# A change to a kernel

A Trainium2 kernel in Tile for eight cores. Each change is traced through the code before it is run; then its result is given, and at the end why.

## The inputs

From the reference program:

~~~python
kernel_name = 'mk_prb_d2_jaxref_r4_7aa8d6'
~~~

The reference program's inputs, by name, type and shape, before any split over the cores:

~~~text
L0_attn_x: bfloat16 [2, 2048, 256]
L0_attn_w_qkv: bfloat16 [256, 768]
L0_attn_w_out: bfloat16 [256, 256]
L0_ffn_w1: bfloat16 [1024, 256]
L0_ffn_b1: bfloat16 [1024]
L0_ffn_w2: bfloat16 [256, 1024]
L0_ffn_b2: bfloat16 [256]
L1_attn_time_mix_k: bfloat16 [256]
L1_attn_time_mix_v: bfloat16 [256]
L1_attn_time_mix_r: bfloat16 [256]
L1_attn_W_k: bfloat16 [256, 256]
L1_attn_W_v: bfloat16 [256, 256]
L1_attn_W_r: bfloat16 [256, 256]
L1_attn_W_o: bfloat16 [256, 256]
L1_attn_time_decay: bfloat16 [256]
L1_attn_time_first: bfloat16 [256]
L1_ffn_router: bfloat16 [256, 8]
L1_ffn_experts_gate: bfloat16 [8, 256, 128]
L1_ffn_experts_up: bfloat16 [8, 256, 128]
L1_ffn_experts_down: bfloat16 [8, 128, 256]
L1_ffn_shared_gate: bfloat16 [256, 256]
L1_ffn_shared_up: bfloat16 [256, 256]
L1_ffn_shared_down: bfloat16 [256, 256]
~~~

## The kernel

This version passes the check below. Parts that the changes do not touch are left out, as marked.

~~~python
import numpy as np
import ml_dtypes
import concourse.bass as bass
import concourse.tile as tile
from concourse import mybir
F32 = mybir.dt.float32
BF = mybir.dt.bfloat16
I32 = mybir.dt.int32
ALU = mybir.AluOpType
ACTF = mybir.ActivationFunctionType
P = 128
NCH = 4
CH = 512
BLK = 128
HB = BLK + 1
SL = 130
GROUPS = [list(range(8))]
NEG = -1.0e30
ONES = float(np.array([1.0, 1.0], ml_dtypes.bfloat16).view(np.float32)[0])
def input_shard_spec():
    return {"L0_attn_x": ("core_a", None, None)}
def _tables():
    T, D = 2048, 16
    inv = 1.0 / (10000.0 ** (np.arange(0, D, 2, dtype=np.float32) / np.float32(D)))
    fr = np.outer(np.arange(T, dtype=np.float32), inv.astype(np.float32)).astype(np.float32)
    cos, sin = np.cos(fr).T, np.sin(fr).T
    c16 = np.repeat(cos, 2, axis=0)
    s16 = np.repeat(sin, 2, axis=0).copy()
    s16[0::2] *= -1.0
    tq = np.tile(np.concatenate([c16, s16], 0), (4, 1))
    tc_ = np.tile(c16, (8, 1))
    ts_ = np.tile(s16, (8, 1))
    return [np.ascontiguousarray(a).astype(ml_dtypes.bfloat16) for a in (tq, tc_, ts_)]
class CountedPE:
    def __init__(self, eng):
        self.eng, self.cols = eng, 0.0
    def matmul(self, out, lhsT, rhs, **kw):
        part = lhsT.partition_size() / 128.0 if out.partition_size() > 32 else 0.25
        self.cols += part * out.free_size()
        return self.eng.matmul(out, lhsT=lhsT, rhs=rhs, **kw)
    def transpose(self, out, src, ident):
        self.cols += out.free_size()
        return self.eng.transpose(out, src, ident)
def kernel(tc, ins, outs):
    nc = tc.nc
    out = outs[0]
    V, S, G, SY = nc.vector, nc.scalar, nc.gpsimd, nc.sync
    PE = CountedPE(nc.tensor)
# ... lines 49 to 62 left out
    with ctx:
        cp = ctx.enter_context(tc.sbuf_pool(name="const", bufs=1))
        wk = ctx.enter_context(tc.sbuf_pool(name="work", bufs=2))
        pp = ctx.enter_context(tc.sbuf_pool(name="probs", bufs=5))
        ps_s = ctx.enter_context(tc.psum_pool(name="ps_s", bufs=2))
        ps_pv = ctx.enter_context(tc.psum_pool(name="ps_pv", bufs=1))
        ps_mm = ctx.enter_context(tc.psum_pool(name="ps_mm", bufs=3))
        def mm_tile():
            return ps_mm.tile([P, 512], F32, name="mm")
        def tr_tile():
            t = ps_mm.tile([P, 1024], BF, name="trp", tag="mm")
            return t
        ET = mybir.EngineType
        ctx.enter_context(tc.manual_schedule(engines={ET.PE, ET.Activation, ET.DVE, ET.Pool, ET.SP}))
        def after(inst, dep):
            tc.add_manual_dep(inst.ins if hasattr(inst, "ins") else inst, (dep.ins if hasattr(dep, "ins") else dep).name,
                              mybir.DependencyInfo(mybir.DependencyClass.Sync, mybir.DependencyReason.DATA), reason="order")
        xo = cp.tile([P, 4, 256], BF, name="xo")
        for c in range(4):
            (SY if c == 0 else G).dma_start(out=xo[:, c, :], in_=x[bass.ds(j * BLK + CH * c, BLK), :])
        cst = cp.tile([P, 3 * P], BF, name="cst")
        SY.dma_start(out=cst[:], in_=cst_d[:, :])
        ident, causal, onesm = cst[:, 0:P], cst[:, P:2 * P], cst[:, 2 * P:3 * P]
        wqkv = ins["L0_attn_w_qkv"]
        wraw = cp.tile([P, 2, 3, 64], BF, name="wraw")
        for s in range(3):
            S.dma_start(out=wraw[:, :, s, :], in_=wqkv.rearrange("(k p) c -> p k c", p=P)[:, :, bass.ds(j * 64 + 256 * s, 64)])
        tq = cp.tile([P, 2048], BF, name="tq")
        tcos = cp.tile([P, 2048], BF, name="tcos")
        tsin = cp.tile([P, 2048], BF, name="tsin")
        def rope_load(c):
            for d, t in ((tq_d, tq), (tc_d, tcos), (ts_d, tsin)):
                SY.dma_start(out=t[:, CH * c:CH * (c + 1)], in_=d[:, CH * c:CH * (c + 1)])
        rope_load(0)
        w1n = cp.tile([P, 8, 256], BF, name="w1n")
        def mid_loads(dep):
            after(SY.dma_start(out=w1n[:], in_=ins["L0_ffn_w1"].rearrange("(n p) d -> p n d", p=P)), dep)
            rope_load(1)
        w2n = cp.tile([P, 2, 1024], BF, name="w2n")
        xh = cp.tile([4, 256], BF, name="xh")
        hm = cp.tile([P, 4], F32, name="hm")
        vecb = cp.tile([P, 24], BF, name="vecb")
        vec = cp.tile([P, 24], F32, name="vec")
        wn = cp.tile([P, 4, 2, 256], BF, name="wn")
        wout = cp.tile([P, 4, 256], BF, name="wout")
        gate = cp.tile([P, 2, 8, P], BF, name="gate")
        up = cp.tile([P, 2, 8, P], BF, name="up")
        down = cp.tile([P, 8, 256], BF, name="down")
        sgu = cp.tile([P, 2, 2, 256], BF, name="sgu")
        sdown = cp.tile([P, 2, 256], BF, name="sdown")
        rout = cp.tile([P, 2, 8], BF, name="rout")
        rout32 = cp.tile([P, 2, 8], F32, name="rout32")
# ... lines 115 to 117 left out
        def mid2_loads(dep):
# ... lines 119 to 123 left out
            for i, n in enumerate(("W_k", "W_v", "W_r", "W_o")):
                SY.dma_start(out=wn[:, i, :, :], in_=ins["L1_attn_" + n].rearrange("(n p) d -> p n d", p=P))
            SY.dma_start(out=xh[0:1, :], in_=x[bass.ds((j * BLK + 2047) % 2048, 1), :])
            for c in range(1, 4):
                SY.dma_start(out=xh[c:c + 1, :], in_=x[bass.ds(j * BLK + (CH * c - 1), 1), :])
            for hh in range(4):
                SY.dma_start(out=wout[32 * hh:32 * hh + 16, :, :],
                             in_=ins["L0_attn_w_out"].rearrange("(g r) c -> r g c", r=64)[16 * hh:16 * hh + 16, :, :])
            rope_load(2)
        def late_loads(dep):
            after(SY.dma_start(out=hm[:], in_=hm_d[bass.ds(pid, 1), :, :].rearrange("a p f -> (a p) f")), dep)
            SY.dma_start(out=rout[:], in_=ins["L1_ffn_router"].rearrange("(k p) e -> p k e", p=P))
            for t, n in ((gate, "experts_gate"), (up, "experts_up")):
                for k in range(2):
                    SY.dma_start(out=t[:, k, :, :], in_=ins["L1_ffn_" + n][:, k * P:(k + 1) * P, :].rearrange("e p d -> p e d"))
            SY.dma_start(out=down[:], in_=ins["L1_ffn_experts_down"].rearrange("e p d -> p e d"))
            for i, n in enumerate(("shared_gate", "shared_up")):
                SY.dma_start(out=sgu[:, i, :, :], in_=ins["L1_ffn_" + n].rearrange("(k p) d -> p k d", p=P))
            SY.dma_start(out=sdown[:], in_=ins["L1_ffn_shared_down"].rearrange("(k p) d -> p k d", p=P))
            rope_load(3)
        def rsqrt(vin, shape, pool, nm):
            y = pool.tile(shape, F32, name=nm + "y")
            V.tensor_scalar(y[:], vin, 1e-5, None, op0=ALU.add)
            G.tensor_tensor(y[:], y[:], neg_half[:], op=ALU.pow)
            return y
        wqk = cp.tile([P, 2, 3, 4, 32], BF, name="wqk")
        def wqk_prep():
            for k in range(2):
                q4 = wraw[:, k, 0, :].rearrange("p (h d) -> p h d", d=16)
                k4 = wraw[:, k, 1, :].rearrange("p (h d) -> p h d", d=16)
                for dst, lo, src, sw in ((0, 0, q4, 0), (0, 16, q4, 1), (1, 0, k4, 0), (1, 16, k4, 0), (2, 0, k4, 1), (2, 16, k4, 1)):
                    o = wqk[:, k, dst, :, lo:lo + 16]
                    if sw:
                        G.tensor_copy(o[:, :, 0:16:2], src[:, :, 1:16:2])
                        V.tensor_copy(o[:, :, 1:16:2], src[:, :, 0:16:2])
                    else:
                        (V if lo == 0 else G).tensor_copy(o, src)
        qT = cp.tile([P, 2048], BF, name="qT")
        kTz = [cp.tile([P, 2048], BF, name=f"kT{i}") for i in range(2)]
        half_mask = cp.tile([P, 2], F32, name="half_mask")
        head_ones = cp.tile([P, 4], BF, name="head_ones")
        head_mask = cp.tile([P, 4], F32, name="head_mask")
        nrm = cp.tile([P, 4], F32, name="nrm")
        obuf = cp.tile([P, 3 * CH], BF, name="obuf")
        vv = cp.tile([P, 16, 4, 32], BF, name="vv")
        xs = [cp.tile([P, 2, P], BF, name=f"xs{c}") for c in range(4)]
        xg = [cp.tile([P, 8, 2, P], BF, name=f"xg{c}") for c in range(4)]
        xlast = cp.tile([P, 40, 2], BF, name="xlast")
        eps = cp.tile([P, 1], F32, name="eps")
        V.memset(eps[:], 1e-5)
        neg_half = cp.tile([P, 2], F32, name="neg_half")
        V.memset(neg_half[:], -0.5)
        def ownln(c0, c1, between=None):
            n_ = c1 - c0
            st = wk.tile([P, n_, 6], F32, name=f"st{c0}", bufs=1)
            mv = wk.tile([P, n_, 2], F32, name=f"mv{c0}", bufs=1)
# ... lines 180 to 183 left out
            rs = wk.tile([P, n_], F32, name=f"rs{c0}", bufs=1)
            S.activation(rs[:], mv[:, :, 1], ACTF.Sqrt, bias=eps[:])
            if between is not None:
                between()
            V.reciprocal(rs[:], rs[:])
            xn = wk.tile([P, n_, 256], BF, name=f"xn{c0}", bufs=1)
            for n in range(n_):
                V.tensor_scalar(xn[:, n, :], xo[:, c0 + n, :], mv[:, n, 0:1], rs[:, n:n + 1], op0=ALU.subtract, op1=ALU.mult)
            for n in range(n_):
                tp = tr_tile()
                for m in range(2):
                    PE.transpose(tp[:, m * P:(m + 1) * P], xn[:, n, m * P:(m + 1) * P], ident)
                last = S.copy(xs[c0 + n][:], tp[:, 0:256].rearrange("p (m t) -> p m t", m=2))
            return last
        def xgather(c):
            with tc.collective(replica_groups=GROUPS, shared_outs=[xg[c][:]], sems=1) as cc:
                (sem,) = cc.sems
                inc = cc.remote_dma_broadcast_einops(xg[c][:], xs[c][:], remote_sem=sem, repeat="R p k t -> S p R k t")
                cc.wait_inc(sem, inc, acquire=[xg[c][:]])
        def xlast_copy(c):
            return G.tensor_copy(xlast[:, 8 + 8 * c:16 + 8 * c, :], xg[c][:, :, :, P - 1])
        def prep(c):
            tcols = slice(CH * c, CH * (c + 1))
            def xr(k):
                return xg[c][:, bass.ds(grp * 4, 4), k, :]
            def proj(w):
                pt = mm_tile()
                for k in range(2):
                    PE.matmul(pt[:], lhsT=wqk[:, k, w, :, :].rearrange("p h d -> p (h d)"), rhs=xr(k), start=(k == 0), stop=(k == 1))
                return pt
            V.tensor_tensor(qT[:, tcols], proj(0)[:], tq[:, tcols], op=ALU.mult)
            yield 1
            ka = wk.tile([P, CH], BF, name="ka", bufs=1)
            V.tensor_tensor(ka[:], proj(1)[:], tcos[:, tcols], op=ALU.mult)
            yield 1
            kb = wk.tile([P, CH], BF, name="kb", bufs=1)
            V.tensor_tensor(kb[:], proj(2)[:], tsin[:, tcols], op=ALU.mult)
            V.tensor_tensor(ka[:], ka[:], kb[:], op=ALU.add)
            for i in range(2):
                V.tensor_scalar(kTz[i][:, tcols], ka[:], half_mask[:, i:i + 1], None, op0=ALU.mult)
            yield 1
            pv = mm_tile()
            for n in range(4):
                for k in range(2):
                    PE.matmul(pv[:, n * 64:(n + 1) * 64], lhsT=xg[c][:, bass.ds(grp * 4 + n, 1), k, :].rearrange("p a t -> p (a t)"), rhs=wraw[:, k, 2, :],
                              start=(k == 0), stop=(k == 1))
            V.tensor_copy(vv[:, 4 * c:4 * c + 4, :, 0:16], pv[:, 0:256].rearrange("p (n h d) -> p n h d", n=4, h=4))
            yield 1
            sqq = wk.tile([P, 2, CH], BF, name="sqq")
            G.tensor_tensor(sqq[:, 0, :], qT[:, tcols], qT[:, tcols], op=ALU.mult)
            G.tensor_tensor(sqq[:, 1, :], ka[:], ka[:], op=ALU.mult)
            yield 4
            pv = mm_tile()
            for i in range(2):
                for n in range(4):
                    PE.matmul(pv[:, 16 * i + 4 * n:16 * i + 4 * n + 4], lhsT=sqq[:, i, n * P:(n + 1) * P], rhs=head_ones[:],
                              start=True, stop=True, skip_group_check=True)
            V.tensor_reduce(nrm[:, c:c + 1], pv[:, 0:32], axis=mybir.AxisListType.X, op=ALU.max)
            yield 1
        osend = [cp.tile([P, 8, SL], BF, name=f"osend{i}") for i in range(2)]
        ohalo = cp.tile([P, 1], BF, name="ohalo")
        V.memset(ohalo[:], 0.0)
        recvs = [cp.tile([P, 8, SL], BF, name=f"recv{i}") for i in range(3)]
        pvts = {}
        def qk(c, kb, hp):
            r = kb - 4 * c
            qs = 128 * r if r > 0 else 0
            n = 512 - qs
            sc = ps_s.tile([P, 2, 512], F32, name="sc")
            for h2 in range(2):
                rows = slice(64 * h2, 64 * h2 + 64)
                PE.matmul(sc[:, h2, 0:n], lhsT=kTz[hp][rows, kb * P:(kb + 1) * P],
                          rhs=qT[rows, CH * c + qs:CH * (c + 1)], start=True, stop=(r < 0), skip_group_check=True)
            if r >= 0:
                for h2 in range(2):
                    PE.matmul(sc[:, h2, 0:P], lhsT=ident, rhs=causal, start=False, stop=True, skip_group_check=True)
            pr = pp.tile([P, 2, 512], BF, name="pr")
            S.activation(pr[:, :, 0:n], sc[:, :, 0:n], ACTF.Exp, scale=0.25)
            return pr
        def pv_mm(c, kb, prs):
            r = kb - 4 * c
            qs = 128 * r if r > 0 else 0
            n = 512 - qs
            if kb == 0:
                pvts[c] = ps_pv.tile([P, 512], F32, name="pvt")
            pvt = pvts[c]
            for hp in range(2):
                for h2 in range(2):
                    h = hp + 2 * h2
                    PE.matmul(pvt[32 * h:32 * h + 32, qs:512], lhsT=vv[:, kb, h, :], rhs=prs[hp][:, h2, 0:n],
                              start=(kb == 0), stop=(kb == 4 * c + 3), skip_group_check=True)
        safe = {}
        def normalise(pvt, dst):
            ot = wk.tile([P, 16, 32], F32, name="ot", bufs=1)
            V.transpose(ot[:].rearrange("p b r -> p (b r)"), pvt[:])
            rc = wk.tile([P, 16], F32, name="rc")
            V.reciprocal(rc[:], ot[:, :, 16])
            yield 1
            V.tensor_tensor(on[:, :, 0:16], ot[:, :, 0:16], rc[:].unsqueeze(2).to_broadcast([P, 16, 16]), op=ALU.mult)
            V.transpose(dst, on[:].rearrange("p b r -> p (b r)"))
        def norm(c):
            slot = 2 * CH * (c % 2)
            yield from normalise(pvts[c], obuf[:, slot:slot + CH])
            yield 1
            os_ = osend[c % 2]
            own = os_[:, bass.ds(grp * 4, 4), :]
            off = safe[c // 2] * -CH + slot if c % 2 else slot
            ob = obuf[:, bass.ds(off, CH)] if c % 2 else obuf[:, slot:slot + CH]
            V.tensor_copy(own[:, :, 1:HB], ob.rearrange("p (s t) -> p s t", s=4))
            E = S.copy if c == 3 else V.tensor_copy
            E(own[:, 1:4, 0:1], ob.rearrange("p (s t) -> p s t", s=4)[:, 0:3, P - 1:P])
            E(own[:, 0:1, 0:1], ohalo[:].unsqueeze(1))
            if c < 3:
                V.tensor_copy(ohalo[:], obuf[:, bass.ds(off + 511, 1)] if c % 2 else obuf[:, slot + 511:slot + 512])
            rv = recvs[c % 3]
            with tc.collective(replica_groups=GROUPS, shared_outs=[rv[:]], sems=1) as cc:
                (sem,) = cc.sems
                inc = cc.remote_dma_broadcast_einops(rv[:], os_[:], remote_sem=sem, rearrange="R p S t -> S p R t")
                cc.wait_inc(sem, inc, acquire=[rv[:]])
            yield 1
        def guard_flag(pair):
            ind = wk.tile([P, 1], BF, name="ind")
            mx = wk.tile([P, 1], F32, name="gmx")
            V.tensor_reduce(mx[:], nrm[:, 0:2 * pair + 2], axis=mybir.AxisListType.X, op=ALU.max)
            V.tensor_scalar(ind[:], mx[:], 240.0, None, op0=ALU.is_gt)
            pt = mm_tile()
            PE.matmul(pt[0:1, 0:1], lhsT=ind[:], rhs=head_sum[:], start=True, stop=True)
            fl = wk.tile([1, 1], I32, name="fl")
            V.tensor_scalar(fl[:], pt[0:1, 0:1], 1.0, None, op0=ALU.min)
            safe[pair] = fl
        def safe_attention(pair):
            pr = xg[0][:].rearrange("p a k t -> p (a k) t")
            prT = xg[1][:].rearrange("p a k t -> p (a k) t")
            qm = prT[:, 4:8, :]
            blk = lambda b: bass.ds(b * P, P)
            with tc.For_i(0, 8) as i:
                g = i + 8 * pair
                def scores(kb, diag):
                    t = ps_s.tile([P, 2, 512], F32, name="sc")
                    for h in range(4):
                        PE.matmul(t[:, 0, h * P:(h + 1) * P], lhsT=qm[:, h, :], rhs=kTz[h % 2][:, blk(kb)],
                                  start=True, stop=not diag, skip_group_check=True)
                        if diag:
                            PE.matmul(t[:, 0, h * P:(h + 1) * P], lhsT=causal, rhs=ident, start=False, stop=True, skip_group_check=True)
                    return t[:, 0, :].rearrange("p (h k) -> p h k", h=4)
                for h in range(4):
                    V.tensor_scalar(qm[:, h, :], qT[:, blk(g)], head_mask[:, h:h + 1], None, op0=ALU.mult)
                m = wk.tile([P, 4], F32, name="rowmax")
                V.tensor_reduce(m[:], scores(g, True), axis=mybir.AxisListType.X, op=ALU.max)
                with tc.For_i(0, g) as kb:
                    m2 = wk.tile([P, 4], F32, name="rowmax2")
                    V.tensor_reduce(m2[:], scores(kb, False), axis=mybir.AxisListType.X, op=ALU.max)
                    V.tensor_tensor(m[:], m[:], m2[:], op=ALU.max)
                V.tensor_scalar(m[:], m[:], -0.25, None, op0=ALU.mult)
                po = ps_pv.tile([P, 512], F32, name="pvt") if pair else mm_tile()
                PE.matmul(po[:, 0:P], lhsT=wz[:, 0:P], rhs=wz[:, 0:P], start=True, stop=False, skip_group_check=True)
                def block(kb, diag):
                    t = scores(kb, diag)
                    for h in range(4):
                        S.activation(pr[:, h, :], t[:, h, :], ACTF.Exp, scale=0.25, bias=m[:, h:h + 1])
                    tp = ps_s.tile([P, 2, 1024], BF, name="trs", tag="sc")
                    for h in range(4):
                        PE.transpose(tp[:, 0, h * P:(h + 1) * P], pr[:, h, :], ident)
                    V.tensor_copy(prT[:, 0:4, :].rearrange("p h t -> p (h t)"), tp[:, 0, 0:512])
                    vb = prT[:, 8, :].rearrange("p (h d) -> p h d", h=4)
                    V.tensor_copy(vb, vv[:, bass.ds(kb, 1), :, :].rearrange("p a h d -> p (a h) d"))
                    for h in range(4):
                        PE.matmul(po[32 * h:32 * h + 32, 0:P], lhsT=vb[:, h, :], rhs=prT[:, h, :],
                                  start=False, stop=diag, skip_group_check=True)
                with tc.For_i(0, g) as kb:
                    block(kb, False)
                block(g, True)
                ot = wk.tile([P, 16, 32], F32, name="ot", bufs=1)
                V.transpose(ot[:, 0:4, :].rearrange("p b r -> p (b r)"), po[:, 0:P])
                rc = wk.tile([P, 16], F32, name="rc")
                V.reciprocal(rc[:, 0:4], ot[:, 0:4, 16])
                V.tensor_tensor(on[:, 0:4, 0:16], ot[:, 0:4, 0:16], rc[:, 0:4].unsqueeze(2).to_broadcast([P, 4, 16]), op=ALU.mult)
                V.transpose(obuf[:, blk(i)], on[:, 0:4, :].rearrange("p b r -> p (b r)"))
        def guard(pair):
            safe[pair] = nc.values_load(safe[pair][0:1, 0:1], engines=[ET.PE, ET.Activation, ET.DVE, ET.Pool, ET.SP], min_val=0, max_val=1)
            with tc.If(safe[pair] > 0, preferred_fallthrough_block=True):
                safe_attention(pair)
        w1T = cp.tile([P, 2, 1024], BF, name="w1T")
        w2T = cp.tile([P, 8, 256], BF, name="w2T")
        hg = wk.tile([P, 8, 2, 2 * HB], BF, name="hg", bufs=1)
        al1 = cp.tile([P, 8], F32, name="al1")
        wAB = cp.tile([P, 3, 2, 2, 256], BF, name="wAB")
        woT = cp.tile([P, 2, 256], BF, name="woT")
        woc = cp.tile([P, 4, 256], BF, name="woc")
        fb = cp.tile([P, 2, 4, HB], F32, name="fb")
        fbc = cp.tile([P, 2, 4, HB], F32, name="fbc")
        wdec_rep = cp.tile([P, 2, P], F32, name="wdec_rep")
        w128 = cp.tile([P, 2, 4], F32, name="w128")
        wcum = cp.tile([P, 2, P], F32, name="wcum")
        uwc = cp.tile([P, 8], F32, name="uwc")
        on = cp.tile([P, 16, 32], BF, name="on")
        tree = fbc[:].rearrange("p n c t -> p (n c t)")
        sg2 = fb[:].rearrange("p n c t -> p (n c t)").bitcast(BF)[:, 0:2048].rearrange("p (n d) -> p n d", n=2)
        al2 = cp.tile([P, 2], F32, name="al2")
        om = cp.tile([P, 6], F32, name="om")
        rsum = cp.tile([P, 4], F32, name="rsum")
        fbb = cp.tile([P, 2, 4, HB], BF, name="fbb")
        def memsets():
# ... lines 387 to 396 left out
            for i in range(2):
                for h in range(4):
                    G.memset(half_mask[32 * h:32 * h + 32, i:i + 1], float(h % 2 == i))
            G.memset(on[:, :, 16:32], 0.0)
        def memsets2():
            dep = G.memset(zz[:], 0.0)
            G.memset(pcar[:], NEG)
            G.memset(qcar[:], 0.0)
            for i in range(2):
                G.memset(qls[i][:, :, 0:1], 0.0)
                G.memset(qas[i][:, :, 0:1], 1.0)
            return dep
        sg1 = hg[:].rearrange("p m h t -> p (m h t)")[:, 0:2048].rearrange("p (n d) -> p n d", n=8)
        def abs_mean(dst, w, sign, n, size):
            G.tensor_tensor(w[:], w[:], sign, op=ALU.mult)
            yield 1
            half = size // 2
            t = tree[:, 0:n * half].rearrange("p (n d) -> p n d", n=n)
            G.tensor_tensor(t, w[:, :, 0:half], w[:, :, half:size], op=ALU.add)
            yield 1
            while half > 1:
                half //= 2
                G.tensor_tensor(t[:, :, 0:half], t[:, :, 0:half], t[:, :, half:2 * half], op=ALU.add)
            G.tensor_scalar(dst[:].unsqueeze(2), t[:, :, 0:1], 1.0 / size, None, op0=ALU.mult)
        def wprep():
            for m in range(2):
                tp = tr_tile()
                for n in range(8):
                    PE.transpose(tp[:, n * P:(n + 1) * P], sg1[:, n, m * P:(m + 1) * P], ident)
                V.tensor_copy(w1T[:, m, :], tp[:])
                yield 1
            for n in range(2):
                S.activation(sg2[:, n, :], w2n[:, n, :], ACTF.Sign)
                yield 1
            for n in range(2):
                tp = tr_tile()
                for kk in range(8):
                    PE.transpose(tp[:, kk * P:(kk + 1) * P], sg2[:, n, kk * P:(kk + 1) * P], ident)
# ... lines 435 to 461 left out
        ident32 = cp.tile([P, P], F32, name="ident32")
        def consts2():
            G.tensor_copy(ident32[:], ident)
            G.tensor_copy(rout32[:], rout[:])
            G.tensor_scalar(sdown[:], sdown[:], 0.5, None, op0=ALU.mult)
        def consts():
            G.tensor_copy(vec[:, 0:20], vecb[:, 0:20])
            for m in range(2):
                G.tensor_scalar(wdec_rep[:, m, :], zz[:], wdec[:, m:m + 1], None, op0=ALU.add)
            G.tensor_scalar(w128[:], wdec_rep[:, :, 0:4], 128.0, None, op0=ALU.mult)
            uw = wk.tile([P, 2], F32, name="uw", bufs=1)
            G.tensor_tensor(uw[:], wdec, ufirst, op=ALU.add)
            G.tensor_scalar(uwc[:, 0:2], uw[:], 30.0, None, op0=ALU.add)
            G.tensor_scalar(uwc[:, 2:4], uw[:], -30.0, None, op0=ALU.add)
            G.tensor_scalar(uwc[:, 4:6], uw[:], -0.5, None, op0=ALU.mult)
            G.tensor_scalar(uwc[:, 6:8], wdec, -1.0, None, op0=ALU.mult)
            G.tensor_scalar(om[:], vec[:, 10:16], -1.0, 1.0, op0=ALU.mult, op1=ALU.add)
# ... lines 479 to 491 left out
        xno = wk.tile([P, 2, 4, HB], BF, name="xno", bufs=1)
        xoT = wk.tile([P, 2, 4, HB], BF, name="xoT", bufs=1)
        def ffn_hidden(m):
            if True:
                ph = ps_s.tile([P, 2, 512], F32, name="sc")
                for half in range(2):
                    for k in range(2):
                        PE.matmul(ph[:, half, 0:2 * HB], lhsT=w1T[:, k, m * P:(m + 1) * P],
                                  rhs=xno[:, k, 2 * half:2 * half + 2, :].rearrange("p c t -> p (c t)"), start=(k == 0), stop=(k == 1))
                S.activation(hg[:, m, :, :], ph[:, :, 0:2 * HB], ACTF.Gelu, bias=b1[:, m:m + 1], scale=al1[:, m:m + 1])
        def ffn_out():
            for half in range(2):
                for n in range(2):
                    pf = mm_tile()
                    for k in range(8):
                        PE.matmul(pf[:, 0:2 * HB], lhsT=w2T[:, k, n * P:(n + 1) * P], rhs=hg[:, k, half, :], start=(k == 0), stop=(k == 7))
# ... lines 508 to 511 left out
                    yield 1
                pm = mm_tile()
                for n in range(2):
                    PE.matmul(pm[:, 0:2 * HB], lhsT=onesm, rhs=fbb[:, n, 2 * half:2 * half + 2, :].rearrange("p c t -> p (c t)"), start=(n == 0), stop=(n == 1))
# ... lines 516 to 520 left out
        pcar = cp.tile([P, 2, 1], F32, name="pcar")
        qcar = cp.tile([P, 2, 1], F32, name="qcar")
        zz = cp.tile([P, P], F32, name="zz")
        qls = [cp.tile([P, 2, P + 1], F32, name=f"ql{i}") for i in range(2)]
        qas = [cp.tile([P, 2, P + 1], F32, name=f"qa{i}") for i in range(2)]
        def exchange(src, shape, nm):
            dst = wk.tile([P, 8] + shape, F32, name=nm)
            with tc.collective(replica_groups=GROUPS, shared_outs=[dst[:]], sems=1) as cc:
                (sem,) = cc.sems
                inc = cc.remote_dma_broadcast_einops(dst[:], src[:], remote_sem=sem, repeat="R p f -> S p R f")
                cc.wait_inc(sem, inc, acquire=[dst[:]])
            return dst
        def piece(c):
            rv = recvs[c % 3]
            ql, qa = qls[c % 2], qas[c % 2]
            def mm_tile():
                return ps_mm.tile([P, 512], F32, name="mm")[:]
            own = [rv[:, bass.ds(grp * 4 + r, 1), :].rearrange("p a t -> p (a t)") for r in range(4)]
            pa = mm_tile()
            for n in range(2):
                for r in range(4):
                    PE.matmul(pa[:, n * 256:n * 256 + HB], lhsT=woc[:, r, n * P:(n + 1) * P], rhs=own[r][:, 0:HB], start=(r == 0), stop=(r == 3))
            xc = wk.tile([P, 2, HB], F32, name="xc")
            V.tensor_tensor(xc[:], pa.rearrange("p (n t) -> p n t", n=2)[:, :, 0:HB], fbc[:, :, c, :], op=ALU.add)
            sq = wk.tile([P, 2, HB], BF, name="sq")
            V.tensor_tensor(sq[:], xc[:], xc[:], op=ALU.mult)
            yield 2
            pvr = mm_tile()
            for n in range(2):
                PE.matmul(pvr[:, 0:1], lhsT=sq[:, n, 1:HB], rhs=onesm[:, 0:1], start=(n == 0), stop=(n == 1))
            for n in range(2):
                PE.matmul(pvr[:, 1:2], lhsT=sq[:, n, 0:1].to_broadcast([P, P]), rhs=onesm[:, 0:1], start=(n == 0), stop=(n == 1))
            rs = rsqrt(pvr[:, 0:2], [P, 2], wk, "l1")
            rsh = wk.tile([P, 2], BF, name="rsh")
            G.tensor_copy(rsh[:, 0:1], rs[:, 0:1])
            G.tensor_tensor(rsh[:, 1:2], rs[:, 0:1], rsh[:, 0:1], op=ALU.subtract)
            yield 3
            prs = mm_tile()
            for i in range(2):
                PE.matmul(prs[:, 0:P], lhsT=rsh[:, i:i + 1].to_broadcast([P, P]), rhs=ident, start=(i == 0), stop=(i == 1))
            rsb = prs[:, 0:P].unsqueeze(1).to_broadcast([P, 2, P])
            xb = wk.tile([P, 2, HB], BF, name="xn1b")
            V.tensor_tensor(xb[:, :, 1:HB], xc[:, :, 1:HB], rsb, op=ALU.mult)
            if c == 0:
                V.tensor_scalar(xb[:, :, 0], xc[:, :, 0], rs[:, 1:2], hm[:, 0:1], op0=ALU.mult, op1=ALU.mult)
            else:
                V.tensor_scalar(xb[:, :, 0], xc[:, :, 0], rs[:, 1:2], None, op0=ALU.mult)
            xnf = wk.tile([P, 2, P], F32, name="xn1f")
            V.tensor_tensor(xnf[:], xc[:, :, 1:HB], rsb, op=ALU.mult)
            yield 2
            pkv = mm_tile()
            for i in range(3):
                if i == 2:
                    pr3 = mm_tile()
                for e in range(2):
                    o = pr3[:, e * P:(e + 1) * P] if i == 2 else pkv[:, (2 * i + e) * P:(2 * i + e + 1) * P]
                    first = True
                    for m in range(2):
                        for ab in range(2):
                            PE.matmul(o, lhsT=wAB[:, i, ab, m, e * P:(e + 1) * P],
                                      rhs=xb[:, m, (1 - ab):(1 - ab) + P], start=first, stop=(m == 1 and ab == 1))
                            first = False
                if i == 0:
                    yield 1
                if i == 1:
                    kv = wk.tile([P, 2, 2, P], F32, name="kv")
                    V.tensor_copy(kv[:].rearrange("p a e t -> p (a e t)"), pkv)
                    kk, v_ = kv[:, 0], kv[:, 1]
                    pl = wk.tile([P, 2, P + 1], F32, name="pl")
                    for m in range(2):
                        V.tensor_tensor_scan(pl[:, m, 1:], wdec_rep[:, m, :], kk[:, m, :], NEG, op0=ALU.add, op1=ALU.max)
                    pe_ = wk.tile([P, 2], F32, name="pend")
                    V.tensor_copy(pe_[:], pl[:, :, P])
                    pall = exchange(pe_, [2], "pall")
                    yield 1, "P"
            for m in range(2):
                PE.matmul(pr3[:, 256:264], lhsT=xnf[:, m, :], rhs=rout32[:, m, :], start=(m == 0), stop=(m == 1))
            rt = wk.tile([P, 2, P], F32, name="rt")
            S.activation(rt[:], pr3[:, 0:256].rearrange("p (e t) -> p e t", e=2), ACTF.Tanh, scale=0.5)
            lg = wk.tile([P, 8], F32, name="lg")
            V.tensor_copy(lg[:], pr3[:, 256:264])
            kw = wk.tile([P, 2, P], F32, name="kw", bufs=1)
            for m in range(2):
                V.tensor_scalar(kw[:, m, :], kk[:, m, :], uwc[:, 6 + m:7 + m], None, op0=ALU.add)
            acts = wk.tile([P, 10, P], BF, name="acts")
            def gu(g, which):
                units = list(range(4 * g, min(4 * g + 4, 10)))
                pt = mm_tile()
                for ui, u in enumerate(units):
                    for k in range(2):
                        lt = (gate, up)[which][:, k, u, :] if u < 8 else sgu[:, which, k, (u - 8) * P:(u - 7) * P]
                        PE.matmul(pt[:, ui * P:(ui + 1) * P], lhsT=lt, rhs=xb[:, k, 1:HB], start=(k == 0), stop=(k == 1))
                return pt
            def gate_act(g, pg):
                w = 512 if g < 2 else 256
                th = wk.tile([P, 512], BF, name="th")
                S.activation(th[:, 0:w], pg[:, 0:w], ACTF.Tanh, scale=0.5)
                s1 = wk.tile([P, 512], BF, name="s1")
                V.scalar_tensor_tensor(s1[:, 0:w], th[:, 0:w], 1.0, pg[:, 0:w], op0=ALU.add, op1=ALU.mult)
                return s1
            def up_act(g, s1, pu):
                w = 512 if g < 2 else 256
                units = list(range(4 * g, min(4 * g + 4, 10)))
                V.tensor_tensor(acts[:, units[0]:units[0] + len(units), :].rearrange("p e t -> p (e t)"), s1[:, 0:w], pu[:, 0:w], op=ALU.mult)
            yield 1
            t8 = wk.tile([P, 8], F32, name="t8")
            V.max(t8[:], lg[:])
            nm = wk.tile([P, 1], F32, name="nm")
            V.tensor_scalar(nm[:], t8[:, 0:1], -1.0, None, op0=ALU.mult)
            pg = gu(0, 0)
            yield 1
            ex = wk.tile([P, 8], F32, name="ex")
            sm = wk.tile([P, 1], F32, name="sm")
            S.activation(ex[:], lg[:], ACTF.Exp, bias=nm[:], accum_out=sm[:])
            s1 = gate_act(0, pg)
            pu = gu(0, 1)
            yield 1
            chain = wk.tile([P, 2, 5], F32, name="pchain")
            V.tensor_copy(chain[:, :, 0:1], pcar[:])
            for m in range(2):
                V.tensor_tensor_scan(chain[:, m, 1:5], w128[:, m, :], pall[:, bass.ds(grp * 4, 4), m], chain[:, m, 0:1], op0=ALU.add, op1=ALU.max)
            V.tensor_copy(pl[:, :, 0:1], chain[:, :, bass.ds(j, 1)])
            for m in range(2):
                V.scalar_tensor_tensor(pl[:, m, 1:P], wcum[:, m, 0:P - 1], pl[:, m, 0:1], pl[:, m, 1:P], op0=ALU.add, op1=ALU.max)
            d2 = wk.tile([P, 2, P], F32, name="d2", bufs=1)
            V.tensor_tensor(d2[:], pl[:, :, 0:P], kw[:], op=ALU.subtract)
            ee = wk.tile([P, 3, 2, P], F32, name="ee")
# ... lines 648 to 654 left out
            yield 2
            S.activation(ee[:, 0], ee[:, 0], ACTF.Exp)
            S.activation(ee[:, 1], ee[:, 1], ACTF.Exp, scale=-1.0)
            for m in range(2):
                S.activation(th1[:, m, :], th1[:, m, :], ACTF.Tanh, scale=0.5, bias=uwc[:, 4 + m:5 + m])
            up_act(0, s1, pu)
            pg = gu(1, 0)
            yield 2, "S"
            snv = wk.tile([P, 2, P], F32, name="snv", bufs=1)
# ... lines 664 to 667 left out
            qe = wk.tile([P, 4], F32, name="qe")
# ... lines 669 to 676 left out
            gg = wk.tile([P, 2, P], F32, name="gg")
# ... lines 678 to 686 left out
            cf = wk.tile([P, 8], F32, name="cf")
            V.scalar_tensor_tensor(cf[:], lg[:], t8[:, 1:2], ex[:], op0=ALU.is_ge, op1=ALU.mult)
            cfb = wk.tile([P, 8], BF, name="cfb")
            V.tensor_scalar(cfb[:], cf[:], sm[:], 0.5, op0=ALU.mult, op1=ALU.mult)
            hh = wk.tile([P, 2, P], F32, name="hh")
# ... lines 692 to 705 left out
            qch = wk.tile([P, 2, 5], F32, name="qch")
# ... lines 707 to 710 left out
            qi = wk.tile([P, 2, 1], F32, name="qi")
            V.tensor_copy(qi[:], qch[:, :, bass.ds(j, 1)])
            y = wk.tile([P, 2, P], BF, name="y")
# ... lines 714 to 733 left out
            fo = wk.tile([P, 256], BF, name="fo")
            V.tensor_copy(fo[:], po[:, 0:256])
            fall = wk.tile([P, 8, 256], BF, name="fall", bufs=1)
# ... lines 737 to 744 left out
        def busy(n, t):
            for _ in range(n):
                PE.matmul(t[:, 256:512], lhsT=wz[:, 0:P], rhs=wz[:, 0:256], start=True, stop=True, skip_group_check=True)
        def tail_piece(po):
# ... lines 749 to 751 left out
            t1 = ps_s.tile([P, 2, 512], F32, name="sc")
            t2 = ps_s.tile([P, 2, 512], F32, name="sc")
            pl = wk.tile([P, 2, P + 1], F32, name="pl")
            G.memset(pl[:, :, 0:1], NEG)
            chain = wk.tile([P, 2, 5], F32, name="pchain")
            qch = wk.tile([P, 2, 5], F32, name="qch")
# ... lines 758 to 761 left out
            xc = wk.tile([P, 2, HB], F32, name="xc")
            sq = wk.tile([P, 2, HB], BF, name="sq")
# ... lines 764 to 781 left out
            xb = wk.tile([P, 2, HB], BF, name="xn1b")
            V.tensor_scalar(xb[:, :, 0], xc[:, :, 0], rs[:, 1:2], None, op0=ALU.mult)
            lg = wk.tile([P, 8], F32, name="lg")
# ... lines 785 to 787 left out
            def project(i, o):
                for e in range(2):
                    for m in range(2):
                        for ab in range(2):
                            PE.matmul(o[:, e * P:(e + 1) * P], lhsT=wAB[:, i, ab, m, e * P:(e + 1) * P], rhs=xb[:, m, (1 - ab):(1 - ab) + P],
                                      start=(m == 0 and ab == 0), stop=(m == 1 and ab == 1), skip_group_check=True)
            kp, vp = t1[:, 1, 0:256], t2[:, 1, 0:256]
            project(0, kp)
            v_ = wk.tile([P, 2, 2, P], F32, name="kv")[:, 0]
# ... lines 797 to 799 left out
            t8 = wk.tile([P, 8], F32, name="t8")
            V.max(t8[:], lg[:])
            pe_ = wk.tile([P, 2], F32, name="pend")
# ... lines 803 to 807 left out
            rt = wk.tile([P, 2, P], F32, name="rt")
            S.activation(rt[:], t2[:, 0, 0:256].rearrange("p (e t) -> p e t", e=2), ACTF.Tanh, scale=0.5)
            nm = wk.tile([P, 1], F32, name="nm")
            V.tensor_scalar(nm[:], t8[:, 0:1], -1.0, None, op0=ALU.mult)
            ex = wk.tile([P, 8], F32, name="ex")
            sm = wk.tile([P, 1], F32, name="sm")
            S.activation(ex[:], lg[:], ACTF.Exp, bias=nm[:], accum_out=sm[:])
            ka_ = wk.tile([P, 2, P], F32, name="kw", bufs=1)
            V.tensor_tensor(ka_[:], wcum[:], kk, op=ALU.subtract)
            kb_ = wk.tile([P, 2, P], F32, name="snv", bufs=1)
# ... lines 818 to 824 left out
            acts = wk.tile([P, 10, P], BF, name="acts")
            flat = lambda t, g: t.rearrange("p e t -> p (e t)")[:, 512 * g:min(512 * g + 512, 1280)]
            def gu(g, which, pt):
                units = list(range(4 * g, min(4 * g + 4, 10)))
                for ui, u in enumerate(units):
                    for k in range(2):
                        lt = (gate, up)[which][:, k, u, :] if u < 8 else sgu[:, which, k, (u - 8) * P:(u - 7) * P]
                        PE.matmul(pt[:, ui * P:(ui + 1) * P], lhsT=lt, rhs=xb[:, k, 1:HB], start=(k == 0), stop=(k == 1), skip_group_check=True)
            def gu_tanh(g, pg):
                S.activation(flat(th, g), pg, ACTF.Tanh, scale=0.5)
            def gu_copy(g, pg, pu):
                S.copy(flat(gb, g), pg)
                S.copy(flat(ub, g), pu)
            t3 = ps_s.tile([P, 2, 512], F32, name="sc")
# ... lines 839 to 849 left out
            cf = wk.tile([P, 8], F32, name="cf")
# ... lines 851 to 853 left out
            cfb = wk.tile([P, 8], BF, name="cfb")
# ... lines 855 to 860 left out
            pin = wk.tile([P, 2, 1], F32, name="pin", bufs=1)
            V.tensor_copy(pin[:], chain[:, :, bass.ds(j, 1)])
            d2 = wk.tile([P, 2, P], F32, name="d2", bufs=1)
            for m in range(2):
                V.scalar_tensor_tensor(d2[:, m, :], ka_[:, m, :], pin[:, m, :], kb_[:, m, :], op0=ALU.add, op1=ALU.max)
            ee = wk.tile([P, 3, 2, P], F32, name="ee")
# ... lines 867 to 879 left out
            qe = wk.tile([P, 4], F32, name="qe")
# ... lines 881 to 890 left out
            t4 = ps_s.tile([P, 2, 512], F32, name="sc")
# ... lines 892 to 903 left out
            gg = wk.tile([P, 2, P], F32, name="gg")
            hh = wk.tile([P, 2, P], F32, name="hh")
# ... lines 906 to 926 left out
            qi = wk.tile([P, 2, 1], F32, name="qi")
            V.tensor_copy(qi[:], qch[:, :, bass.ds(j, 1)])
            y = wk.tile([P, 2, P], BF, name="y")
# ... lines 930 to 933 left out
            fo = wk.tile([P, 256], BF, name="fo")
            V.tensor_copy(fo[:], po[:, 0:256])
            fall = wk.tile([P, 8, 256], BF, name="fall", bufs=1)
# ... lines 937 to 942 left out
        def run(*gens):
            for g in gens:
                for _ in g:
                    pass
        head_sum = cp.tile([P, 1], BF, name="head_sum")
        V.memset(head_sum[:], 1.0)
        wz = cp.tile([P, 512], BF, name="wz")
        V.memset(wz[:], 0.0)
        pwz = ps_pv.tile([P, 512], F32, name="pvt")
        def warm(n):
            for _ in range(n):
                PE.matmul(pwz[:], lhsT=wz[:, 0:P], rhs=wz[:], start=True, stop=True, skip_group_check=True)
# ... lines 955 to 967 left out
        HALF = 1.0
# ... lines 969 to 973 left out
        class Filler:
            def __init__(self, gen, chunk=None, after=None):
                self.gen, self.chunk, self.at, self.need, self.done, self.after = gen, chunk, clock[0], None, False, after
                self.n = 0
            def ready(self):
                if self.after is not None:
                    if not self.after.done:
                        return False
                    self.after, self.at = None, clock[0] + 3.0
                if self.at > clock[0] + 1e-6:
                    return False
                if self.chunk is not None and self.chunk >= 2 and "E" not in marks[self.chunk - 2]:
                    return False
                return self.need is None or self.chunk == 0 or self.need in marks[self.chunk - 1]
            def step(self):
                try:
                    d = next(self.gen)
                    self.n += 1
                    d, self.need = d if isinstance(d, tuple) else (d, None)
                    self.at = clock[0] + d
                except StopIteration:
                    self.done = True
                    if self in active:
                        active.remove(self)
        def add(gen, chunk=None, after=None, front=False):
            f = Filler(gen, chunk, after)
            active.insert(0, f) if front else active.append(f)
            return f
        def pump(n=1):
            got = 0
            while got < n:
                for f in active:
                    if f.ready():
                        f.step()
                        if not f.done:
                            got += 1
                        break
                else:
                    return got
            return got
        def drain(fillers, upto=99):
            for f in fillers:
                while not f.done and f.n < (upto if f not in (w2,) else 99):
                    f.step()
        def keep_busy():
            PE.cols = min(PE.cols - 850, 300)
            while PE.cols < -100.0:
                n = min(512, int(-PE.cols) // 64 * 64 + 64)
                PE.matmul(ps_mm.tile([P, 512], F32, name="mm")[:, 0:n], lhsT=wz[:, 0:P], rhs=wz[:, 0:n], start=True, stop=True, skip_group_check=True)
        prev = None
        for c in range(4):
# ... lines 1025 to 1036 left out
            elif c == 2:
                p3 = add(prep(3))
                must = [p3]
            else:
                must = []
            for kb in range(4 * c + 4):
                if (c, kb) == (1, 2):
                    drain([pf, p1])
                    guard_flag(0)
                if (c, kb) == (2, 2):
                    consts2()
                if (c, kb) == (2, 10):
                    drain([p2, p3])
                    guard_flag(1)
                if (c, kb) == (1, 4):
                    drain([fal, fi, fw])
                    fa2 = add(abs_mean(al2, w2n, sg2, 2, 1024))
                    guard(0)
                    active.insert(0, nf)
                    for m in range(8):
                        ffn_hidden(m)
# ... lines 1058 to 1061 left out
                    pcs.append(add(piece(0), 0, fo_))
                prs = [qk(c, kb, 0)]
                clock[0] += HALF
                pump(1)
                keep_busy()
                prs.append(qk(c, kb, 1))
                if prev is not None:
                    pv_mm(*prev)
                    if prev[0] != c:
                        if c == 1:
                            xgather(2)
                            xgather(3)
                        nf = add(norm(c - 1), front=True)
                        nf.step()
                        if c == 1:
                            nf.step()
                            active.remove(nf)
                        if c == 3:
                            nf.step()
                            guard(1)
                        if c >= 2:
                            pcs.append(add(piece(c - 1), c - 1, nf))
                if (c, kb) == (1, 1):
                    for i in range(4):
                        dep = xlast_copy(i)
                    late_loads(dep)
                prev = (c, kb, prs)
                clock[0] += HALF
                pump(2)
# ... lines 1091 to 1094 left out
        po3 = ps_pv.tile([P, 512], F32, name="pvt")
# ... lines 1096 to 1106 left out
~~~

## The check

Each version is built for the chip and then run in the instruction-level simulator with its race detector on. The run must end, and the outputs must be finite and agree with the reference within bounds. A version can fail by a data race, a semaphore race, a deadlock, NaN or inf, wrong values, a read of memory that it has not written, or a refusal by the build. The simulator fills memory that was never written with NaN and refuses most reads of bytes that still belong to an earlier tile. Tile gives a tile its slot at its first write; tiles of one tag take their slots in the order in which the code first writes them, while other ready work may be reordered; a deadlock over slots is found when the kernel is built.

## Change 1, to the kernel above

~~~diff
--- before.py
+++ after.py
@@ -164,7 +164,7 @@
         head_ones = cp.tile([P, 4], BF, name="head_ones")
         head_mask = cp.tile([P, 4], F32, name="head_mask")
         nrm = cp.tile([P, 4], F32, name="nrm")
-        obuf = cp.tile([P, 3 * CH], BF, name="obuf")
+        obuf = cp.tile([P, 4 * CH], BF, name="obuf")
         vv = cp.tile([P, 16, 4, 32], BF, name="vv")
         xs = [cp.tile([P, 2, P], BF, name=f"xs{c}") for c in range(4)]
         xg = [cp.tile([P, 8, 2, P], BF, name=f"xg{c}") for c in range(4)]
@@ -282,19 +282,19 @@
             V.tensor_tensor(on[:, :, 0:16], ot[:, :, 0:16], rc[:].unsqueeze(2).to_broadcast([P, 16, 16]), op=ALU.mult)
             V.transpose(dst, on[:].rearrange("p b r -> p (b r)"))
         def norm(c):
-            slot = 2 * CH * (c % 2)
+            slot = 3 * CH * (c % 2)
             yield from normalise(pvts[c], obuf[:, slot:slot + CH])
             yield 1
             os_ = osend[c % 2]
             own = os_[:, bass.ds(grp * 4, 4), :]
-            off = safe[c // 2] * -CH + slot if c % 2 else slot
-            ob = obuf[:, bass.ds(off, CH)] if c % 2 else obuf[:, slot:slot + CH]
+            off = safe[c // 2] * (-CH if c % 2 else CH) + slot
+            ob = obuf[:, bass.ds(off, CH)]
             V.tensor_copy(own[:, :, 1:HB], ob.rearrange("p (s t) -> p s t", s=4))
             E = S.copy if c == 3 else V.tensor_copy
             E(own[:, 1:4, 0:1], ob.rearrange("p (s t) -> p s t", s=4)[:, 0:3, P - 1:P])
             E(own[:, 0:1, 0:1], ohalo[:].unsqueeze(1))
             if c < 3:
-                V.tensor_copy(ohalo[:], obuf[:, bass.ds(off + 511, 1)] if c % 2 else obuf[:, slot + 511:slot + 512])
+                V.tensor_copy(ohalo[:], obuf[:, bass.ds(off + 511, 1)])
             rv = recvs[c % 3]
             with tc.collective(replica_groups=GROUPS, shared_outs=[rv[:]], sems=1) as cc:
                 (sem,) = cc.sems
@@ -316,16 +316,17 @@
             prT = xg[1][:].rearrange("p a k t -> p (a k) t")
             qm = prT[:, 4:8, :]
             blk = lambda b: bass.ds(b * P, P)
+            t = mm_tile()
+            po = ps_pv.tile([P, 512], F32, name="pvt") if pair else mm_tile()
             with tc.For_i(0, 8) as i:
                 g = i + 8 * pair
                 def scores(kb, diag):
-                    t = ps_s.tile([P, 2, 512], F32, name="sc")
                     for h in range(4):
-                        PE.matmul(t[:, 0, h * P:(h + 1) * P], lhsT=qm[:, h, :], rhs=kTz[h % 2][:, blk(kb)],
+                        PE.matmul(t[:, h * P:(h + 1) * P], lhsT=qm[:, h, :], rhs=kTz[h % 2][:, blk(kb)],
                                   start=True, stop=not diag, skip_group_check=True)
                         if diag:
-                            PE.matmul(t[:, 0, h * P:(h + 1) * P], lhsT=causal, rhs=ident, start=False, stop=True, skip_group_check=True)
-                    return t[:, 0, :].rearrange("p (h k) -> p h k", h=4)
+                            PE.matmul(t[:, h * P:(h + 1) * P], lhsT=causal, rhs=ident, start=False, stop=True, skip_group_check=True)
+                    return t[:].rearrange("p (h k) -> p h k", h=4)
                 for h in range(4):
                     V.tensor_scalar(qm[:, h, :], qT[:, blk(g)], head_mask[:, h:h + 1], None, op0=ALU.mult)
                 m = wk.tile([P, 4], F32, name="rowmax")
@@ -335,16 +336,15 @@
                     V.tensor_reduce(m2[:], scores(kb, False), axis=mybir.AxisListType.X, op=ALU.max)
                     V.tensor_tensor(m[:], m[:], m2[:], op=ALU.max)
                 V.tensor_scalar(m[:], m[:], -0.25, None, op0=ALU.mult)
-                po = ps_pv.tile([P, 512], F32, name="pvt") if pair else mm_tile()
                 PE.matmul(po[:, 0:P], lhsT=wz[:, 0:P], rhs=wz[:, 0:P], start=True, stop=False, skip_group_check=True)
                 def block(kb, diag):
-                    t = scores(kb, diag)
+                    sc = scores(kb, diag)
                     for h in range(4):
-                        S.activation(pr[:, h, :], t[:, h, :], ACTF.Exp, scale=0.25, bias=m[:, h:h + 1])
-                    tp = ps_s.tile([P, 2, 1024], BF, name="trs", tag="sc")
+                        S.activation(pr[:, h, :], sc[:, h, :], ACTF.Exp, scale=0.25, bias=m[:, h:h + 1])
+                    tp = t[:].bitcast(BF)
                     for h in range(4):
-                        PE.transpose(tp[:, 0, h * P:(h + 1) * P], pr[:, h, :], ident)
-                    V.tensor_copy(prT[:, 0:4, :].rearrange("p h t -> p (h t)"), tp[:, 0, 0:512])
+                        PE.transpose(tp[:, h * P:(h + 1) * P], pr[:, h, :], ident)
+                    V.tensor_copy(prT[:, 0:4, :].rearrange("p h t -> p (h t)"), tp[:, 0:512])
                     vb = prT[:, 8, :].rearrange("p (h d) -> p h d", h=4)
                     V.tensor_copy(vb, vv[:, bass.ds(kb, 1), :, :].rearrange("p a h d -> p (a h) d"))
                     for h in range(4):
@@ -353,12 +353,12 @@
                 with tc.For_i(0, g) as kb:
                     block(kb, False)
                 block(g, True)
-                ot = wk.tile([P, 16, 32], F32, name="ot", bufs=1)
-                V.transpose(ot[:, 0:4, :].rearrange("p b r -> p (b r)"), po[:, 0:P])
-                rc = wk.tile([P, 16], F32, name="rc")
-                V.reciprocal(rc[:, 0:4], ot[:, 0:4, 16])
-                V.tensor_tensor(on[:, 0:4, 0:16], ot[:, 0:4, 0:16], rc[:, 0:4].unsqueeze(2).to_broadcast([P, 4, 16]), op=ALU.mult)
-                V.transpose(obuf[:, blk(i)], on[:, 0:4, :].rearrange("p b r -> p (b r)"))
+                ot = prT[:, 9:11, :].rearrange("p a t -> p (a t)").bitcast(F32).rearrange("p (b r) -> p b r", r=32)
+                rc = prT[:, 11, :].bitcast(F32)[:, 0:4]
+                V.transpose(ot.rearrange("p b r -> p (b r)"), po[:, 0:P])
+                V.reciprocal(rc, ot[:, :, 16])
+                V.tensor_tensor(on[:, 0:4, 0:16], ot[:, :, 0:16], rc.unsqueeze(2).to_broadcast([P, 4, 16]), op=ALU.mult)
+                V.transpose(obuf[:, bass.ds(i * P + CH, P)], on[:, 0:4, :].rearrange("p b r -> p (b r)"))
         def guard(pair):
             safe[pair] = nc.values_load(safe[pair][0:1, 0:1], engines=[ET.PE, ET.Activation, ET.DVE, ET.Pool, ET.SP], min_val=0, max_val=1)
             with tc.If(safe[pair] > 0, preferred_fallthrough_block=True):
@@ -565,8 +565,6 @@
                 V.tensor_scalar(xb[:, :, 0], xc[:, :, 0], rs[:, 1:2], hm[:, 0:1], op0=ALU.mult, op1=ALU.mult)
             else:
                 V.tensor_scalar(xb[:, :, 0], xc[:, :, 0], rs[:, 1:2], None, op0=ALU.mult)
-            xnf = wk.tile([P, 2, P], F32, name="xn1f")
-            V.tensor_tensor(xnf[:], xc[:, :, 1:HB], rsb, op=ALU.mult)
             yield 2
             pkv = mm_tile()
             for i in range(3):
@@ -594,11 +592,11 @@
                     pall = exchange(pe_, [2], "pall")
                     yield 1, "P"
             for m in range(2):
-                PE.matmul(pr3[:, 256:264], lhsT=xnf[:, m, :], rhs=rout32[:, m, :], start=(m == 0), stop=(m == 1))
+                PE.matmul(pr3[:, 256:264], lhsT=xc[:, m, 1:HB], rhs=rout32[:, m, :], start=(m == 0), stop=(m == 1))
             rt = wk.tile([P, 2, P], F32, name="rt")
             S.activation(rt[:], pr3[:, 0:256].rearrange("p (e t) -> p e t", e=2), ACTF.Tanh, scale=0.5)
             lg = wk.tile([P, 8], F32, name="lg")
-            V.tensor_copy(lg[:], pr3[:, 256:264])
+            V.tensor_scalar(lg[:], pr3[:, 256:264], rs[:, 0:1], None, op0=ALU.mult)
             kw = wk.tile([P, 2, P], F32, name="kw", bufs=1)
             for m in range(2):
                 V.tensor_scalar(kw[:, m, :], kk[:, m, :], uwc[:, 6 + m:7 + m], None, op0=ALU.add)
@@ -1077,7 +1075,6 @@
                             nf.step()
                             active.remove(nf)
                         if c == 3:
-                            nf.step()
                             guard(1)
                         if c >= 2:
                             pcs.append(add(piece(c - 1), c - 1, nf))
~~~

### Trace

**Step 1: the hunks.**
- `obuf` grows from 3·512 to 4·512 bf16 columns.
- `norm`: the odd slot moves from column 1024 to 1536. Even chunks now also read at a register offset.
- `safe_attention`: `t` and `po` are made once, before the loop. `t` leaves tag `sc` (and `trs`) for tag `mm`, one bank. `tp` becomes a bf16 view of `t`.
- `ot` and `rc` leave pool `work` for rows 9 to 11 of `prT` (`xg[1]`). Results go to `obuf` at `i * P + CH`.
- `piece`: tile `xnf` goes. The router multiplies `xc` and scales by `rs[:, 0:1]` afterwards.
- Main loop: one `nf.step()` before `guard(1)` is removed.

**Step 2: obuf ranges.** The safe path writes 512+128·i for i = 0..7: 512–639 first, 1024–1151 at i = 4, 1408–1535 last. Its first chunk is at 512–1023, its second at 1024–1535. `off` for even c is `safe * CH + 0`, giving 0 or 512. For odd c it is 1536 − 512·safe, giving 1536 or 1024. All four match a writer: `normalise` fills 0–511 or 1536–2047, and the loop fills the middle. The largest end is 2048, exactly the tile width. The halo column `off + 511` is the last token of the chosen chunk. With safe = 0 nothing reads the unwritten middle.

**Step 3: is `safe[c // 2]` a register when an even chunk needs it?** `guard_flag` stores a tile there; only `guard` replaces it with the loaded value.
- c = 0: at (1,0) two steps run. The first stops at the yield in `normalise`; the second writes `obuf` and stops at `norm`'s `yield 1`. Then `active.remove(nf)` takes it out, and `active.insert(0, nf)` follows `guard(0)`. `off` is computed in the third step, after the load.
- c = 2: at (3,0) one step runs, then `guard(1)`; `off` comes two steps later.

`engines=[...ET.DVE...]` covers the copies, and Activation covers `S.copy` for c = 3.

**Step 4: the removed step.** After one step for c = 2, `ot` and `rc` are live across the `If`; `on` and `obuf[0:512]` are written afterwards. Does the safe branch spoil `ot`? It formerly took the same `ot` tag with `bufs=1`, which would now conflict. It now writes `prT[:, 9:11, :]` and row 11 instead, so neither work tag is requested there. `on` is written by both, but `norm(2)` rewrites columns 0:16 of all blocks in its second step, and no route leaves columns 16:32 changed. The old order mattered because both wrote columns 0–511; those ranges are now disjoint. `pvts[2]` is read by `V.transpose(ot...)` in step one, before `po` takes the single `pvt` slot, and `pvts[3]` first appears at (3,1). No slot cycle there.

**Step 5: the scratch rows.** `prT` has 16 rows of 128 bf16. Rows 0–3 are transposed probabilities, 4–7 `qm`, 8 `vb`, 9–10 `ot` (512 B, 128 fp32, so `[P,4,32]`), 11 `rc` (64 fp32, four used). No overlap. Start offsets are multiples of 256 B, so fp32 alignment holds. `xg[0]` and `xg[1]` have had their last readers: `drain([pf, p1])` at (1,2) finishes prep(1), and `xlast_copy` runs at (1,1), before `guard(0)` at (1,4).

**Step 6: one bank for scores and transposes.** `t` is 512 fp32, 2 KiB; the view is 1024 bf16, of which 0–511 are written, in unit steps of even length, which the Trainium skill's PSUM page says lands each element at its own address. The activations read `sc` before the transposes write the same bank. These are accesses to one tile, so Tile orders Activation, PE and Vector on it. The next `scores` begins each head with `start=True`, clearing the bits; each head's diagonal addition follows its own start immediately, so a later head's clear does not break an open sum. `po` is another tile and hence another bank: its accumulation from the `wz` matmul through `start=False` is untouched.

**Step 7: can tag `mm` run out?** Three slots.
- Pair 0 needs two (`t`, `po`). Printed fillers then alive, such as prep, consume their `mm` tiles before yielding, and no piece is added until after `guard(0)`.
- Pair 1 needs one. Only pieces 0 and 1 can be open, as piece 2 is added after `guard(1)`. Across printed yields a piece holds one tile: `pkv` at i = 0, later `pg`, then `pu` (`gate_act` reads `pg` before `gu(0, 1)` is made), then `pg` again. `pr3` is made and read without a yield. Two plus one is three. Parts of the piece's end are left out.

First writes of `t` and `po` now occur inside a loop although the tiles are made outside. The loop's full back edge separates trips, and each trip overwrites both before reading.

**Step 8: the router.** `pvr[:, 0:1]` is `sq[:, n, 1:HB]` transposed times a column of `onesm`, so `rs[:, 0:1]` carries one value per token on the partitions. `pr3[:, 256:264]` has tokens on its partitions as well, lhsT being `xc[:, m, 1:HB]`, `[128,128]` fp32. The normalising factor depends on the token only, so it comes out of the sum over features: `lg` equals the former product, without the hi/lo bf16 rounding. Operands are legal: fp32 with fp32, start 4 bytes into the row; the Vector op has one PSUM tensor and an fp32 pointer scalar. `rs` is written by the Pool `pow` and Tile orders that before the read.

**Step 9: longer lives of `xc` and `rs`.** Each has two `work` buffers. Could piece 2 ask for `xc` before piece 0's router matmul? `ready` holds chunk 2 until `"E"` is in `marks[0]`. The lines that set the marks are left out, but piece 0 already keeps `xb` (two buffers) past the router, for `gu(1, 0)`, and piece 2 needs that tag two yields after `xc`. In the tail, single-buffered tags such as `kw` already require earlier pieces to be past the router. Nothing printed gives a cycle.

**Step 10: space.** `obuf` adds 1 KiB per partition; `xn1f` gave back two buffers of 1 KiB. PSUM stays at 4 + 1 + 3 = 8 banks.

**Step 11: weighing.** No fault was found. The riskiest new access is the even chunk's register-offset read of `obuf`; it is closed by `guard` replacing `safe[pair]` before the third step of `norm`. The residual doubts are slots of tag `mm` around the branch and tiles first written inside the loop. The forecast is a pass.

Verdict before the run: it passes the check (chance of passing: 77 in 100).

### Result

The version passed the check.

## Why change 1 passed

A near version deadlocked:

~~~text
concourse.bass_interp.DeadlockException: Deadlock detected!
Tile mm_1700 (needed by I-1682, BassTileConditionalBlock from kernel.py::364) is waiting for a slot of tag 'mm' (without tag= or offset=, a tile's tag is its name) of pool 'ps_mm' (bufs=3); only 1 of that tag's slots is held (by mm_1648), but this control-flow block can't start until as many are free as its body uses.
If the tiles on a line above must be live at the same time, raise bufs= for their tag or give some of them another tag.
Core 0, ins I-1803, InstTensorTensor from kernel.py::282 deadlocked waiting for instruction I-1801, InstTensorTensor from kernel.py::360 to complete in instruction I-1803
[cut]
~~~

From that version to this one:

~~~diff
--- before.py
+++ after.py
@@ -317,8 +317,9 @@
             qm = prT[:, 4:8, :]
             blk = lambda b: bass.ds(b * P, P)
+            t = mm_tile()
+            po = ps_pv.tile([P, 512], F32, name="pvt") if pair else mm_tile()
             with tc.For_i(0, 8) as i:
                 g = i + 8 * pair
                 def scores(kb, diag):
-                    t = mm_tile()
                     for h in range(4):
                         PE.matmul(t[:, h * P:(h + 1) * P], lhsT=qm[:, h, :], rhs=kTz[h % 2][:, blk(kb)],
@@ -336,11 +337,10 @@
                     V.tensor_tensor(m[:], m[:], m2[:], op=ALU.max)
                 V.tensor_scalar(m[:], m[:], -0.25, None, op0=ALU.mult)
-                po = ps_pv.tile([P, 512], F32, name="pvt") if pair else mm_tile()
                 PE.matmul(po[:, 0:P], lhsT=wz[:, 0:P], rhs=wz[:, 0:P], start=True, stop=False, skip_group_check=True)
                 def block(kb, diag):
-                    t = scores(kb, diag)
+                    sc = scores(kb, diag)
                     for h in range(4):
-                        S.activation(pr[:, h, :], t[:, h, :], ACTF.Exp, scale=0.25, bias=m[:, h:h + 1])
-                    tp = tr_tile()
+                        S.activation(pr[:, h, :], sc[:, h, :], ACTF.Exp, scale=0.25, bias=m[:, h:h + 1])
+                    tp = t[:].bitcast(BF)
                     for h in range(4):
                         PE.transpose(tp[:, h * P:(h + 1) * P], pr[:, h, :], ident)
~~~

The place most likely to break is the slot demand of the conditional block. The message states the rule: a control-flow block "can't start until as many are free as its body uses". In the near version `scores` made `t = mm_tile()` at each call, `block` made `tp = tr_tile()` (also tag `mm`), and `po` was made inside the loop (from tag `mm` for pair 0 only). Its run stopped with `mm_1700`, needed by a `BassTileConditionalBlock`, waiting although only one of three slots was held, by `mm_1648`. So that body needed all three. I-1803, the `V.tensor_tensor` into `on` in `normalise` (line 282), waited on I-1801, the one into `on` in the body of that block (line 360), which had not completed because the block could not start; likely the holder's release lay behind the block in the fixed order.

Here `t = mm_tile()` stands once before `tc.For_i(0, 8)`, every `scores` call refills it, and `tp = t[:].bitcast(BF)` reuses its bank. The body then needs two `mm` slots for pair 0 (`t`, `po`) and one for pair 1, where `po` is a `pvt` tile. Beside one held slot that fits in `bufs=3`.

The reuse is sound because each `block` reads the scores in `S.activation` before the transposes overwrite the bank, and nothing reads those scores later; Tile orders the accesses of different engines to one tile, and the PE's own follow its queue.

The trace in hindsight. The forecast was right. Step 7 decided it: it counts two slots for pair 0 and one for pair 1, which is the count that the near version exceeded. It did not state that a block waits for its whole need at once, nor that it can deadlock with slots still free; its "Two plus one is three" is that sum all the same.

Step 10: "`xn1f` gave back two buffers of 1 KiB" recounts correctly: 2·128 fp32 is 1024 B, twice.

Steps 7 and 9 rested partly on left-out lines (the end of `piece`, the setting of `marks`, the tail). The pass settles for the build the doubt about `mm` slots, and shows that the build accepts tiles first written inside the loop. Behaviour on a chip is not run.

To carry over. When a change moves tiles into or out of a Tile `If` or loop body, count the slots of each tag that the whole body uses, and add those held by other tiles that are live when the block starts.
